# A change to a kernel

A Trainium2 kernel in Tile for eight cores. Each change is traced through the code before it is run; then its result is given, and at the end why.

## The inputs

From the reference program:

~~~python
kernel_name = 'mk_seq_postln_d1_jaxref_r8_28d2cb'
~~~

The reference program's inputs, by name, type and shape, before any split over the cores:

~~~text
L0_attn_x: bfloat16 [4, 1024, 128]
L0_attn_W_Q: bfloat16 [128, 128]
L0_attn_W_K: bfloat16 [128, 128]
L0_attn_W_V: bfloat16 [128, 128]
L0_attn_W_O: bfloat16 [128, 128]
L0_ffn_Wg: bfloat16 [128, 8]
L0_ffn_bg: bfloat16 [8]
L0_ffn_W1: bfloat16 [8, 128, 512]
L0_ffn_b1: bfloat16 [8, 512]
L0_ffn_W2: bfloat16 [8, 512, 128]
L0_ffn_b2: bfloat16 [8, 128]
~~~

## The kernel

This version passes the check below. Lines that stand in the diff are not repeated here, as marked.

~~~python
import numpy as np
from contextlib import ExitStack
from concourse import bass, mybir
from concourse.masks import make_identity
BF = mybir.dt.bfloat16
F32 = mybir.dt.float32
A = mybir.AluOpType
F = mybir.ActivationFunctionType
AX = mybir.AxisListType
B, S, D, H, DK, E, HID = 4, 1024, 128, 16, 8, 8, 512
NQ = 512
SC = 1.0 / float(np.sqrt(8.0))
def input_shard_spec():
    return {"L0_attn_x": (("core_a", "core_b"), None, None)}
def _bf16(a):
    import ml_dtypes
    return np.ascontiguousarray(a.astype(np.float32)).astype(ml_dtypes.bfloat16)
def _tables():
    theta = 1.0 / 10000.0 ** (np.arange(0, DK, 2, dtype=np.float32) / DK)
    ang = np.arange(S, dtype=np.float32)[None, :] * theta.astype(np.float32)[:, None]
    cos, sin = np.cos(ang), np.sin(ang)
    cos8 = np.concatenate([cos, cos], 0)
    sin8 = np.concatenate([-sin, sin], 0)
# ... lines 24 to 79 stand in the diff
        nc.sync.dma_start(w1[:], ins["L0_ffn_W1"][:, :, :].rearrange("e f h -> f e h"))
        w1r0 = cp.tile([128, E, HID], BF, name="w1r0")
        nc.sync.dma_start(w1r0[:], ins["L0_ffn_W1"][:, 0, :].partition_broadcast(128))
        w2 = cp.tile([128, E, 4, D], BF, name="w2")
# ... lines 84 to 142 stand in the diff
            for t in range(4):
                tt = 4 * h + t
# ... lines 145 to 151 stand in the diff
                    j = 2 * jp + jj
                    nc.tensor.matmul(sc[:, jj, co:co + n],
# ... lines 154 to 355 stand in the diff
            nc.scalar.activation(hT[:], ps[:], F.Gelu_apprx_tanh)
# ... lines 357 to 363 stand in the diff
            for m in range(2):
# ... lines 365 to 388 stand in the diff
~~~

## The check

Each version is built for the chip and then run in the instruction-level simulator with its race detector on. The run must end, and the outputs must be finite and agree with the reference within bounds. A version can fail by a data race, a semaphore race, a deadlock, NaN or inf, wrong values, a read of memory that it has not written, or a refusal by the build. The simulator fills memory that was never written with NaN and refuses most reads of bytes that still belong to an earlier tile. Tile gives a tile its slot at its first write; tiles of one tag take their slots in the order in which the code first writes them, while other ready work may be reordered; a deadlock over slots is found when the kernel is built.

## Change 1, to the kernel above

~~~diff
--- before.py
+++ after.py
@@ -24,56 +24,68 @@
     ktab = np.tile(np.concatenate([cos8, cos8, sin8, sin8], 0), (4, 1))
     qfull = np.tile(np.concatenate([cos8, sin8, cos8, sin8], 0), (4, 1))
     per = np.zeros((2, 128, NQ + 64), np.float32)
+    rowid = np.zeros((2, 128, 4), np.float32)
     for p in range(2):
         q = np.arange(NQ)
         rows = 4 * (q // 2) + 2 * p + q % 2
-        per[p, :, :NQ] = qfull[:, rows]
-        per[p, :, NQ:] = rows[None, :64] >= np.arange(128)[:, None]
-    return _bf16(ktab), _bf16(per)
+        per[p, :, :256] = qfull[:, rows[:256]]
+        per[p, :, 256:320] = rows[None, :64] >= np.arange(128)[:, None]
+        per[p, :, 320:] = qfull[:, rows[256:]]
+        rowid[p] = rows.reshape(4, 128).T
+    return _bf16(ktab), _bf16(per), rowid
 class K:
     pass
 def kernel(tc, ins, outs):
     nc = tc.nc
     x = ins["L0_attn_x"]
     out = outs[0]
-    ktab_np, per_np = _tables()
+    ktab_np, per_np, rowid_np = _tables()
     ktab_d = nc.inline_tensor(ktab_np, name="ktab")
     per_d = nc.inline_tensor(per_np, name="pertab")
+    rowid_d = nc.inline_tensor(rowid_np, name="rowidtab")
     st = ExitStack()
     with st:
         cp = st.enter_context(tc.sbuf_pool(name="const", bufs=1))
         wp = st.enter_context(tc.sbuf_pool(name="work", bufs=3))
-        pp = st.enter_context(tc.psum_pool(name="ps", bufs=3))
         pa = st.enter_context(tc.psum_pool(name="pacc", bufs=2))
+        att = ExitStack()
+        pp = att.enter_context(tc.psum_pool(name="ps", bufs=3))
+        cache = {}
         def acc_tile(shape, dt, name):
             return pa.tile(shape, dt, name=name, tag="acc")
+        def ct(shape, dt, name):
+            if name not in cache:
+                cache[name] = cp.tile(shape, dt, name=name)
+            return cache[name]
         wqk = cp.tile([128, 2, D], BF, name="wqk")
         xk = cp.tile([128, 8, D], BF, name="xk")
         xkv = x[0].rearrange("(t s) d -> s t d", s=128)
+        nc.sync.dma_start(xk[:, 0:4, :], xkv[:, 0:4, :])
         nc.scalar.dma_start(wqk[:, 0, :], ins["L0_attn_W_Q"][:, :])
-        nc.sync.dma_start(xk[:, 0:4, :], xkv[:, 0:4, :])
         nc.scalar.dma_start(wqk[:, 1, :], ins["L0_attn_W_K"][:, :])
-        pid_pe = nc.tensor.partition_id()
-        par_pe = pid_pe % 2
         pid = nc.sync.partition_id()
         par = pid % 2
+        par_pe = nc.tensor.partition_id() % 2
+        ktab = cp.tile([128, S], BF, name="ktabs")
         per = cp.tile([128, NQ + 64], BF, name="per")
-        nc.sync.dma_start(per[:], per_d[bass.ds(par, 1), :, :].rearrange("o a b -> (o a) b"))
-        ktab = cp.tile([128, S], BF, name="ktabs")
+        nc.sync.dma_start(per[:, 0:320], per_d[bass.ds(par, 1), :, 0:320].rearrange("o a b -> (o a) b"))
         nc.scalar.dma_start(ktab[:, 0:512], ktab_d[:, 0:512])
         wv = cp.tile([128, D], BF, name="wv")
-        nc.scalar.dma_start(wv[:], ins["L0_attn_W_V"][:, :])
+        nc.sync.dma_start(wv[:], ins["L0_attn_W_V"][:, :])
         nc.sync.dma_start(xk[:, 4:8, :], xkv[:, 4:8, :])
         nc.sync.dma_start(ktab[:, 512:1024], ktab_d[:, 512:1024])
+        nc.sync.dma_start(per[:, 320:576], per_d[bass.ds(par, 1), :, 320:576].rearrange("o a b -> (o a) b"))
         wo = cp.tile([128, D], BF, name="wo")
         nc.sync.dma_start(wo[:], ins["L0_attn_W_O"][:, :])
         xq = cp.tile([128, 2, 2, D], BF, name="xq")
         xv = x[0].rearrange("(h k p m) d -> p k h (m d)", h=2, p=2, m=2)
         nc.sync.dma_start(xq[:].rearrange("k h m d -> k h (m d)"), xv[bass.ds(par, 1)].rearrange("o k h f -> (o k) h f"))
+        rowid = cp.tile([128, 4], F32, name="rowid")
+        nc.sync.dma_start(rowid[:], rowid_d[bass.ds(par, 1)].rearrange("o a b -> (o a) b"))
         wg = cp.tile([128, E], BF, name="wg")
         nc.sync.dma_start(wg[:], ins["L0_ffn_Wg"][:, :])
-        bg = cp.tile([1, E], BF, name="bg")
-        nc.sync.dma_start(bg[:], ins["L0_ffn_bg"][:][None, :])
+        wgr0 = cp.tile([128, E], BF, name="wgr0")
+        nc.sync.dma_start(wgr0[:], ins["L0_ffn_Wg"][0:1, :].rearrange("a b -> (a b)").partition_broadcast(128))
         b2 = cp.tile([E, D], BF, name="b2")
         nc.sync.dma_start(b2[:], ins["L0_ffn_b2"][:, :])
         w1 = cp.tile([128, E, HID], BF, name="w1")
@@ -84,59 +96,75 @@
         nc.sync.dma_start(w2[:], ins["L0_ffn_W2"][:, :, :].rearrange("e (c h) f -> h e c f", h=128))
         ident = cp.tile([128, 128], BF, name="ident")
         make_identity(nc, ident[:])
-        pq = cp.tile([128, H, 2, 2, 8], BF, name="pq")
-        pk = cp.tile([128, H, 2, 2, 8], BF, name="pk")
-        idv = ident[:].rearrange("d (h e) -> d h e", e=8)
-        for r in range(2):
-            nc.vector.tensor_copy(pq[:, :, r, 0, :], idv)
-            nc.vector.tensor_copy(pq[:, :, r, 1, 0:4], idv[:, :, 4:8])
-            nc.vector.tensor_copy(pq[:, :, r, 1, 4:8], idv[:, :, 0:4])
-            nc.vector.tensor_copy(pk[:, :, 0, r, :], idv)
-            nc.vector.tensor_copy(pk[:, :, 1, r, 0:4], idv[:, :, 4:8])
-            nc.vector.tensor_copy(pk[:, :, 1, r, 4:8], idv[:, :, 0:4])
         va = cp.tile([128, 8, H, 9], BF, name="va")
         nc.gpsimd.memset(va[:, :, :, 8], 1.0)
         odd_bufs = []
-        for i in range(8):
-            ob = cp.tile([128, 2, 4, 128], BF, name=f"odd{i}")
+        for g in range(4):
+            ob = cp.tile([128, 4, 2, 128], BF, name=f"odd{g}")
             nc.gpsimd.memset(ob[:, :, :, 0:64], 0.0)
             odd_bufs.append(ob)
-        ones1 = cp.tile([1, 128], BF, name="ones1")
-        nc.gpsimd.memset(ones1[:], 1.0)
+        onec = cp.tile([128, 1], BF, name="onec")
+        nc.gpsimd.memset(onec[:], 1.0)
         mhalf = cp.tile([128, 2], F32, name="mhalf")
         nc.gpsimd.memset(mhalf[:], -0.5)
         iot = cp.tile([128, 2, E], F32, name="iot")
         nc.gpsimd.iota(iot[:], pattern=[[0, 2], [1, E]], base=0, channel_multiplier=0, allow_small_or_imprecise_dtypes=True)
-        mask = per[:, NQ:]
-        wqp = cp.tile([128, 512], BF, name="wqp")
-        wkp = cp.tile([128, 512], BF, name="wkp")
-        wps = pp.tile([128, 2, 512], F32, name="wps", tag="sc")
-        nc.tensor.matmul(wps[:, 0, :], lhsT=wqk[:, 0, :], rhs=pq[:].rearrange("d h a b e -> d (h a b e)"), start=True, stop=True)
-        nc.tensor.matmul(wps[:, 1, :], lhsT=wqk[:, 1, :], rhs=pk[:].rearrange("d h a b e -> d (h a b e)"), start=True, stop=True)
-        nc.scalar.copy(wqp[:], wps[:, 0, :])
-        nc.scalar.copy(wkp[:], wps[:, 1, :])
+        mask = per[:, 256:320]
+        x1h, x1l = [], []
+        for part in range(2):
+            th = cp.tile([128, 2, 128], BF, name=f"x1h{part}")
+            nc.gpsimd.memset(th[:, :, 0:1], 1.0)
+            tl = cp.tile([128, 2, 128], BF, name=f"x1l{part}")
+            nc.gpsimd.memset(tl[:, :, 0:1], 0.0)
+            x1h.append(th)
+            x1l.append(tl)
+        wgd = cp.tile([128, E], F32, name="wgd")
+        wgh = cp.tile([128, E], BF, name="wgh")
+        wgl = cp.tile([128, E], BF, name="wgl")
+        nc.gpsimd.tensor_tensor(wgd[:], wg[:], wgr0[:], op=A.subtract)
+        nc.gpsimd.tensor_copy(wgh[:], wgd[:])
+        nc.gpsimd.tensor_tensor(wgl[:], wgd[:], wgh[:], op=A.subtract)
+        nc.gpsimd.dma_start(wgh[0:1], ins["L0_ffn_bg"][:][None, :])
+        pq = cp.tile([128, H, 2, 2, 8], BF, name="pq")
+        pk = cp.tile([128, H, 2, 2, 8], BF, name="pk")
+        idv = ident[:].rearrange("d (h e) -> d h e", e=8)
+        wqp = cp.tile([128, 2, 512], BF, name="wqp")
         xT = cp.tile([128, S], BF, name="xT")
+        wvT = cp.tile([128, 128], BF, name="wvT")
+        woT = cp.tile([128, 128], BF, name="woT")
+        q2 = cp.tile([128, 4, NQ], BF, name="q2")
+        k2 = cp.tile([128, 4, S], BF, name="k2")
+        xTq = xT[:].rearrange("d (k p m) -> d k p m", p=2, m=2)
+        def pad_weights():
+            for r in range(2):
+                nc.vector.tensor_copy(pq[:, :, r, 0, :], idv)
+                nc.vector.tensor_copy(pq[:, :, r, 1, 0:4], idv[:, :, 4:8])
+                nc.vector.tensor_copy(pq[:, :, r, 1, 4:8], idv[:, :, 0:4])
+            for r in range(2):
+                nc.vector.tensor_copy(pk[:, :, 0, r, :], idv)
+                nc.vector.tensor_copy(pk[:, :, 1, r, 0:4], idv[:, :, 4:8])
+                nc.vector.tensor_copy(pk[:, :, 1, r, 4:8], idv[:, :, 0:4])
+            wps = pp.tile([128, 2, 512], F32, name="wps", tag="sc")
+            nc.tensor.matmul(wps[:, 0, :], lhsT=wqk[:, 0, :], rhs=pq[:].rearrange("d h a b e -> d (h a b e)"), start=True, stop=True)
+            nc.tensor.matmul(wps[:, 1, :], lhsT=wqk[:, 1, :], rhs=pk[:].rearrange("d h a b e -> d (h a b e)"), start=True, stop=True)
+            nc.scalar.copy(wqp[:, :, 0:128], wps[:, :, 0:128])
+            nc.scalar.copy(wqp[:, :, 128:512], wps[:, :, 128:512])
         def xtrans(h):
             ps = acc_tile([128, 4, 128], BF, "xT_ps")
             for t in range(4):
                 nc.tensor.transpose(ps[:, t, :], xk[:, 4 * h + t, :], ident[:])
             nc.vector.tensor_copy(xT[:, h * 512:(h + 1) * 512], ps[:].rearrange("d t s -> d (t s)"))
-        wvT = cp.tile([128, 128], BF, name="wvT")
-        woT = cp.tile([128, 128], BF, name="woT")
         def wtrans(dst, src):
             ps = acc_tile([128, 128], BF, "wt_ps")
             nc.tensor.transpose(ps[:], src[:], ident[:])
             nc.vector.tensor_copy(dst[:], ps[:])
-        q2 = cp.tile([128, 4, NQ], BF, name="q2")
-        k2 = cp.tile([128, 4, S], BF, name="k2")
-        xTq = xT[:].rearrange("d (k p m) -> d k p m", p=2, m=2)
         def project(g, h):
             ps = pp.tile([128, 2, 512], F32, name="pj", tag="sc")
-            nc.tensor.matmul(ps[:, 0, 0:256].rearrange("p (k o m) -> p k o m", o=1, m=2), lhsT=wqp[:, g * 128:(g + 1) * 128],
+            nc.tensor.matmul(ps[:, 0, 0:256].rearrange("p (k o m) -> p k o m", o=1, m=2), lhsT=wqp[:, 0, g * 128:(g + 1) * 128],
                              rhs=xTq[:, 128 * h:128 * h + 128, bass.ds(par_pe, 1), :],
                              start=True, stop=True)
-            nc.tensor.matmul(ps[:, 1, :], lhsT=wkp[:, g * 128:(g + 1) * 128], rhs=xT[:, h * 512:(h + 1) * 512], start=True, stop=True)
-            nc.vector.tensor_tensor(q2[:, g, h * 256:(h + 1) * 256], ps[:, 0, 0:256], per[:, h * 256:(h + 1) * 256], op=A.mult)
+            nc.tensor.matmul(ps[:, 1, :], lhsT=wqp[:, 1, g * 128:(g + 1) * 128], rhs=xT[:, h * 512:(h + 1) * 512], start=True, stop=True)
+            nc.vector.tensor_tensor(q2[:, g, h * 256:(h + 1) * 256], ps[:, 0, 0:256], per[:, h * 320:h * 320 + 256], op=A.mult)
             nc.vector.tensor_tensor(k2[:, g, h * 512:(h + 1) * 512], ps[:, 1, :], ktab[:, h * 512:(h + 1) * 512], op=A.mult)
         def vproj(h):
             ps = acc_tile([128, 4, 128], F32, "pv")
@@ -145,7 +173,25 @@
                 nc.tensor.matmul(ps[:, t, :], lhsT=xT[:, tt * 128:(tt + 1) * 128], rhs=wvT[:], start=True, stop=True)
             nc.vector.tensor_copy(va[:, 4 * h:4 * h + 4, :, 0:8], ps[:].rearrange("s t (h e) -> s t h e", e=8))
         o = cp.tile([128, 4, 128], BF, name="o")
-        def scores(g, jp, pieces):
+        rz = cp.tile([128, 2, 2, H], F32, name="rz")
+        class Acc:
+            def __init__(self, part):
+                self.t = None
+                self.part = part
+            def pv(self, lhsT, t, c, h):
+                first = self.t is None
+                if first:
+                    self.t = acc_tile([128, 2, H, 9], F32, f"acc{self.part}")
+                nc.tensor.matmul(self.t[:, c, h, :], lhsT=lhsT, rhs=va[:, t, h, :],
+                                 start=first, stop=True, skip_group_check=True)
+            def normalize(self):
+                part = self.part
+                nc.vector.reciprocal(rz[:, part], self.t[:, :, :, 8])
+                nc.vector.tensor_tensor(o[:, 2 * part:2 * part + 2, :].rearrange("p c (j e) -> p c j e", e=8),
+                                        self.t[:, :, :, 0:8],
+                                        rz[:, part].unsqueeze(3).broadcast_to([128, 2, H, 8]), op=A.mult)
+        def unit(acc, g, jp, pieces, masked):
+            base = 2 * acc.part
             sc = pp.tile([128, 2, 512], F32, name="sc", tag="sc")
             for (t, co, qo, n) in pieces:
                 for jj in range(2):
@@ -154,202 +200,188 @@
                                      lhsT=k2[32 * j:32 * j + 32, g, t * 128:(t + 1) * 128],
                                      rhs=q2[32 * j:32 * j + 32, g, qo:qo + n],
                                      start=True, stop=True)
-            return sc
-        def expo(sc, pt, masked):
+            pt = wp.tile([128, 2, 512], BF, name="pt", bufs=6)
             nc.scalar.activation(pt[:], sc[:], F.Exp, scale=SC)
             if masked:
                 v = pt[:].rearrange("p j (a b) -> p j a b", b=128)[:, :, 0:4:3, 0:64]
                 mv = mask.rearrange("p (a b c) -> p a b c", a=1, b=1).broadcast_to([128, 2, 2, 64])
                 nc.vector.tensor_tensor(v, v, mv, op=A.mult)
-        class Acc:
-            def __init__(self, part):
-                self.t = acc_tile([128, 2, H, 9], F32, f"acc{part}")
-                self.first = True
-            def pv(self, lhsT, t, c, h):
-                nc.tensor.matmul(self.t[:, c, h, :], lhsT=lhsT, rhs=va[:, t, h, :],
-                                 start=self.first, stop=True, skip_group_check=True)
-                self.first = False
-        def unit(acc, g, jp, pieces, masked, base):
-            sc = scores(g, jp, pieces)
-            pt = wp.tile([128, 2, 512], BF, name="pt", bufs=5)
-            expo(sc, pt, masked)
             def fin():
                 for (t, co, qo, n) in pieces:
                     for c in range(n // 128):
                         for jj in range(2):
                             acc.pv(pt[:, jj, co + c * 128:co + c * 128 + 128], t, qo // 128 + c - base, 4 * g + 2 * jp + jj)
             return fin
-        def odd_unit(acc, g, jp):
-            sc = scores(g, jp, [(2 * i + 1, 64 * i, 64 * (2 * i + 1), 64) for i in range(4)])
-            pt = odd_bufs[2 * g + jp]
+        def odd_unit(acc, g):
+            part = acc.part
+            sc = pp.tile([128, 2, 512], F32, name="sco", tag="sc")
+            for i in range(2):
+                t = 4 * part + 2 * i + 1
+                for j in range(4):
+                    nc.tensor.matmul(sc[:, 0, j * 128 + 64 * i:j * 128 + 64 * i + 64],
+                                     lhsT=k2[32 * j:32 * j + 32, g, t * 128:(t + 1) * 128],
+                                     rhs=q2[32 * j:32 * j + 32, g, 64 * t:64 * t + 64],
+                                     start=True, stop=True)
+            pt = odd_bufs[g]
             v = pt[:, :, :, 64:128]
-            nc.scalar.activation(v, sc[:, :, 0:256].rearrange("p j (a b) -> p j a b", b=64), F.Exp, scale=SC)
-            mv = mask.rearrange("p (a b c) -> p a b c", a=1, b=1).broadcast_to([128, 2, 4, 64])
+            nc.scalar.activation(v, sc[:, 0, :].rearrange("p (j i c) -> p j i c", j=4, i=2), F.Exp, scale=SC)
+            mv = mask.rearrange("p (a b c) -> p a b c", a=1, b=1).broadcast_to([128, 4, 2, 64])
             nc.vector.tensor_tensor(v, v, mv, op=A.mult)
             def fin():
-                odd_pv(acc, g, jp, 0)
+                for i in range(2):
+                    for j in range(4):
+                        acc.pv(pt[:, j, i, :], 4 * part + 2 * i + 1, i, 4 * g + j)
             return fin
-        def odd_pv(acc, g, jp, part):
-            pt = odd_bufs[2 * g + jp]
-            for i in range(2 * part, 2 * part + 2):
-                for jj in range(2):
-                    acc.pv(pt[:, jj, i, :], 2 * i + 1, i - 2 * part, 4 * g + 2 * jp + jj)
-        rz = cp.tile([128, 2, 2, H], F32, name="rz")
-        def normalize(acc, part):
-            nc.vector.reciprocal(rz[:, part], acc.t[:, :, :, 8])
-            nc.vector.tensor_tensor(o[:, 2 * part:2 * part + 2, :].rearrange("p c (j e) -> p c j e", e=8),
-                                    acc.t[:, :, :, 0:8],
-                                    rz[:, part].unsqueeze(3).broadcast_to([128, 2, H, 8]), op=A.mult)
         UA = [(0, 0, 0, 256), (1, 256, 128, 128), (2, 384, 128, 128)]
         UB = [[(0, 0, 256, 256), (1, 256, 256, 256)],
               [(2, 0, 256, 256), (3, 256, 256, 256)],
               [(4, 0, 256, 256), (5, 256, 384, 128), (6, 384, 384, 128)]]
-        xtrans(0)
-        project(0, 0)
         pend = []
-        def push(f, lag=1):
+        def push(f, lag=2):
             pend.append(f)
             while len(pend) > lag:
                 pend.pop(0)()
-        accA = None
-        steps = []
-        for g in range(4):
-            steps += [("ua", g, 0), ("pb", g), ("ua", g, 1), ("pa", g + 1), ("odd", g, 0), ("odd", g, 1)]
-        for s_ in steps:
-            if s_[0] == "ua":
-                if accA is None:
-                    wtrans(wvT, wv)
-                    vproj(0)
-                    accA = Acc(0)
-                push(unit(accA, s_[1], s_[2], UA, True, 0))
-            elif s_[0] == "odd":
-                push(odd_unit(accA, s_[1], s_[2]))
-            elif s_[0] == "pb":
-                if s_[1] == 0:
-                    xtrans(1)
-                project(s_[1], 1)
-                if s_[1] == 0:
-                    vproj(1)
-                    wtrans(woT, wo)
-            elif s_[0] == "pa" and s_[1] < 4:
-                project(s_[1], 0)
-        push(lambda: normalize(accA, 0))
+        accA, accB = Acc(0), Acc(1)
+        ET = mybir.EngineType
+        with tc.manual_schedule(engines={ET.PE, ET.DVE, ET.Activation}):
+            pad_weights()
+            xtrans(0)
+            project(0, 0)
+            push(unit(accA, 0, 0, UA, True))
+            push(unit(accA, 0, 1, UA, True))
+            wtrans(wvT, wv)
+            vproj(0)
+            project(1, 0)
+            push(odd_unit(accA, 0))
+            push(unit(accA, 1, 0, UA, True))
+            push(unit(accA, 1, 1, UA, True))
+            project(2, 0)
+            push(odd_unit(accA, 1))
+            push(unit(accA, 2, 0, UA, True))
+            xtrans(1)
+            push(unit(accA, 2, 1, UA, True))
+            project(3, 0)
+            push(odd_unit(accA, 2))
+            push(unit(accA, 3, 0, UA, True))
+            vproj(1)
+            push(unit(accA, 3, 1, UA, True))
+            project(0, 1)
+            push(odd_unit(accA, 3))
+        def prep_w1():
+            nc.gpsimd.tensor_tensor(w1[:], w1[:], w1r0[:], op=A.subtract)
+            nc.gpsimd.dma_start(w1[0:1], ins["L0_ffn_b1"][:, :][None, :, :])
+        prep_w1()
         T = [K(), K()]
-        def layernorm(src, dst, nm):
-            stt = cp.tile([128, 2, 6], F32, name=f"st{nm}")
-            mv = cp.tile([128, 2, 2], F32, name=f"mv{nm}")
-            rs = cp.tile([128, 2], F32, name=f"rs{nm}")
+        def lnstats(src, nm):
+            stt = ct([128, 2, 6], F32, f"st{nm}")
+            mv = ct([128, 2, 2], F32, f"mv{nm}")
+            rs = ct([128, 2], F32, f"rs{nm}")
             for m in range(2):
                 nc.vector.bn_stats(stt[:, m, :], src[:, m, :])
             for m in range(2):
                 nc.vector.bn_aggr(mv[:, m, :], stt[:, m, :])
             nc.vector.tensor_scalar(rs[:], mv[:, :, 1], 1e-5, None, op0=A.add)
             nc.gpsimd.tensor_tensor(rs[:], rs[:], mhalf[:], op=A.pow)
-            for m in range(2):
-                nc.vector.tensor_scalar(dst[:, m, :], src[:, m, :], mv[:, m, 0:1], rs[:, m:m + 1], op0=A.subtract, op1=A.mult)
+            return mv, rs
         def post(part):
             k = T[part]
             n = str(part)
             oT_ps = acc_tile([128, 2, 128], BF, "oT_ps")
             for c in range(2):
                 nc.tensor.transpose(oT_ps[:, c, :], o[:, 2 * part + c, :], ident[:])
-            oT = cp.tile([128, 256], BF, name="oT" + n)
+            oT = ct([128, 256], BF, "oT" + n)
             nc.vector.tensor_copy(oT[:], oT_ps[:].rearrange("p c q -> p (c q)"))
             oTv = oT[:].rearrange("e (k m) -> e m k", m=2)
             y_ps = acc_tile([128, 2, 128], F32, "y_ps")
             for m in range(2):
                 nc.tensor.matmul(y_ps[:, m, :], lhsT=oTv[:, m, :], rhs=woT[:], start=True, stop=True)
-            xr = cp.tile([128, 2, 128], F32, name="xr" + n)
+            xr = ct([128, 2, 128], F32, "xr" + n)
             nc.vector.tensor_tensor(xr[:], y_ps[:], xq[:, part], op=A.add)
-            k.x1 = cp.tile([128, 2, 128], F32, name="x1" + n)
-            layernorm(xr, k.x1, "a" + n)
-            x1h = cp.tile([128, 2, 128], BF, name="x1h" + n)
-            nc.vector.tensor_copy(x1h[:], k.x1[:])
-            x1l = cp.tile([128, 2, 128], BF, name="x1l" + n)
-            nc.vector.tensor_tensor(x1l[:], k.x1[:], x1h[:], op=A.subtract)
+            mv, rs = lnstats(xr, "a" + n)
+            xh, xl = x1h[part], x1l[part]
+            for m in range(2):
+                nc.vector.tensor_scalar(xh[:, m, 1:128], xr[:, m, 1:128], mv[:, m, 0:1], rs[:, m:m + 1], op0=A.subtract, op1=A.mult)
             xT_ps = acc_tile([128, 2, 2, 128], BF, "xlT_ps")
             for m in range(2):
-                nc.tensor.transpose(xT_ps[:, 0, m, :], x1h[:, m, :], ident[:])
-            for m in range(2):
-                nc.tensor.transpose(xT_ps[:, 1, m, :], x1l[:, m, :], ident[:])
-            k.xf = cp.tile([128, 2, 128], BF, name="xf" + n)
-            xhl = cp.tile([128, 2, 2, 128], BF, name="xhl" + n)
-            nc.vector.tensor_copy(xhl[:], xT_ps[:])
-            nc.gpsimd.tensor_copy(k.xf[:], xhl[:, 0])
-            nc.gpsimd.memset(k.xf[0:1], 1.0)
+                nc.tensor.transpose(xT_ps[:, 0, m, :], xh[:, m, :], ident[:])
+            k.x1 = ct([128, 2, 128], F32, "x1" + n)
+            for m in range(2):
+                nc.vector.tensor_scalar(k.x1[:, m, :], xr[:, m, :], mv[:, m, 0:1], rs[:, m:m + 1], op0=A.subtract, op1=A.mult)
+            nc.vector.tensor_tensor(xl[:, :, 1:128], k.x1[:, :, 1:128], xh[:, :, 1:128], op=A.subtract)
+            for m in range(2):
+                nc.tensor.transpose(xT_ps[:, 1, m, :], xl[:, m, :], ident[:])
+            k.xf = ct([128, 2, 2, 128], BF, "xf" + n)
+            nc.vector.tensor_copy(k.xf[:], xT_ps[:])
             lg_ps = acc_tile([128, 2, E], F32, "lg_ps")
             for m in range(2):
-                nc.tensor.matmul(lg_ps[:, m, :], lhsT=xhl[:, 0, m, :], rhs=wg[:], start=True, stop=False)
-                nc.tensor.matmul(lg_ps[:, m, :], lhsT=xhl[:, 1, m, :], rhs=wg[:], start=False, stop=False)
-                nc.tensor.matmul(lg_ps[:, m, :], lhsT=ones1[:], rhs=bg[:], start=False, stop=True)
-            lg = cp.tile([128, 2, E], F32, name="lg" + n)
+                nc.tensor.matmul(lg_ps[:, m, :], lhsT=k.xf[:, 0, m, :], rhs=wgh[:], start=True, stop=False)
+                nc.tensor.matmul(lg_ps[:, m, :], lhsT=k.xf[:, 0, m, :], rhs=wgl[:], start=False, stop=False)
+                nc.tensor.matmul(lg_ps[:, m, :], lhsT=k.xf[:, 1, m, :], rhs=wgh[:], start=False, stop=True)
+            lg = ct([128, 2, E], F32, "lg" + n)
             nc.vector.tensor_copy(lg[:], lg_ps[:])
-            mx = cp.tile([128, 2, 8], F32, name="mx" + n)
-            ix = cp.tile([128, 2, 8], mybir.dt.uint32, name="ix" + n)
+            mx = ct([128, 2, 8], F32, "mx" + n)
+            ix = ct([128, 2, 8], mybir.dt.uint32, "ix" + n)
             for m in range(2):
                 nc.vector.max(mx[:, m, :], lg[:, m, :])
+            ex = ct([128, 2, E], F32, "exl" + n)
+            th = ct([128, 2, E], F32, "th" + n)
+            nc.vector.tensor_tensor(ex[:], lg[:], mx[:, :, 0:1].broadcast_to([128, 2, E]), op=A.subtract)
+            nc.scalar.activation(th[:], ex[:], F.Tanh, scale=0.5)
+            for m in range(2):
                 nc.vector.max_index(ix[:, m, :], mx[:, m, :], lg[:, m, :])
-            ixf = cp.tile([128, 2, 2], F32, name="ixf" + n)
+            ixf = ct([128, 2, 2], F32, "ixf" + n)
             nc.vector.tensor_copy(ixf[:], ix[:, :, 0:2])
-            ex = cp.tile([128, 2, E], F32, name="exl" + n)
-            nc.vector.tensor_tensor(ex[:], lg[:], mx[:, :, 0:1].broadcast_to([128, 2, E]), op=A.subtract)
-            nc.scalar.activation(ex[:], ex[:], F.Exp)
-            m0 = cp.tile([128, 2, E], F32, name="m0" + n)
-            m1 = cp.tile([128, 2, E], F32, name="m1" + n)
+            m0 = ct([128, 2, E], F32, "m0" + n)
+            m1 = ct([128, 2, E], F32, "m1" + n)
             nc.vector.tensor_tensor(m0[:], iot[:], ixf[:, :, 0:1].broadcast_to([128, 2, E]), op=A.is_equal)
             nc.vector.tensor_tensor(m1[:], iot[:], ixf[:, :, 1:2].broadcast_to([128, 2, E]), op=A.is_equal)
             nc.vector.tensor_tensor(m0[:], m0[:], m1[:], op=A.add)
+            nc.vector.tensor_scalar(ex[:], th[:], -1.0, 1.0, op0=A.mult, op1=A.add)
+            nc.vector.reciprocal(ex[:], ex[:])
+            nc.vector.scalar_tensor_tensor(ex[:], th[:], 1.0, ex[:], op0=A.add, op1=A.mult)
             nc.vector.tensor_tensor(m0[:], m0[:], ex[:], op=A.mult)
-            sm = cp.tile([128, 2, 2], F32, name="sm" + n)
+            sm = ct([128, 2, 2], F32, "sm" + n)
             nc.vector.tensor_reduce(sm[:, 0, :], ex[:], op=A.add, axis=AX.X)
             nc.vector.tensor_reduce(sm[:, 1, :], m0[:], op=A.add, axis=AX.X)
-            den = cp.tile([128, 2], F32, name="den" + n)
+            den = ct([128, 2], F32, "den" + n)
             nc.vector.scalar_tensor_tensor(den[:], sm[:, 0, :], 1e-8, sm[:, 1, :], op0=A.mult, op1=A.add)
             nc.vector.reciprocal(den[:], den[:])
-            k.sel = cp.tile([128, 2, E], F32, name="sel" + n)
+            k.sel = ct([128, 2, E], F32, "sel" + n)
             nc.vector.tensor_tensor(k.sel[:], m0[:], den[:].unsqueeze(2).broadcast_to([128, 2, E]), op=A.mult)
-            selb = cp.tile([128, 2, E], BF, name="selb" + n)
+            selb = ct([128, 2, E], BF, "selb" + n)
             nc.vector.tensor_copy(selb[:], k.sel[:])
             sT_ps = acc_tile([E, 2, 128], BF, "sT_ps")
             for m in range(2):
                 nc.tensor.transpose(sT_ps[:, m, :], selb[:, m, :], ident[:])
-            sT = cp.tile([E, 2, 128], BF, name="sT" + n)
+            sT = ct([E, 2, 128], BF, "sT" + n)
             nc.vector.tensor_copy(sT[:], sT_ps[:])
             bb_ps = acc_tile([128, 2, 128], F32, "bb_ps")
             for m in range(2):
                 nc.tensor.matmul(bb_ps[:, m, :], lhsT=sT[:, m, :], rhs=b2[:], start=True, stop=True)
-            k.ac = cp.tile([128, 2, 128], F32, name="ac" + n)
+            k.ac = ct([128, 2, 128], F32, "ac" + n)
             nc.vector.tensor_tensor(k.ac[:], bb_ps[:], k.x1[:], op=A.add)
-        def prep_w1():
-            nc.gpsimd.tensor_tensor(w1[:], w1[:], w1r0[:], op=A.subtract)
-            nc.gpsimd.dma_start(w1[0:1], ins["L0_ffn_b1"][:, :][None, :, :])
-        accB = [None]
         nu = 0
         for g in range(4):
             for jp in range(2):
                 for ui, u in enumerate(UB):
-                    if accB[0] is None:
-                        push(lambda: None, lag=0)
-                        accB[0] = Acc(1)
-                    f = unit(accB[0], g, jp, u, ui == 2, 2)
-                    if ui == 2:
-                        def f2(f=f, g=g, jp=jp):
-                            f()
-                            odd_pv(accB[0], g, jp, 1)
-                        push(f2)
-                    else:
-                        push(f)
+                    push(unit(accB, g, jp, u, ui == 2))
                     nu += 1
                     if nu == 2:
+                        accA.normalize()
+                        wtrans(woT, wo)
+                    if nu == 4:
                         post(0)
-                    if nu == 3:
-                        prep_w1()
-        push(lambda: normalize(accB[0], 1), lag=0)
+                    if jp == 0 and ui == 2 and g < 3:
+                        project(g + 1, 1)
+            push(odd_unit(accB, g))
+        push(accB.normalize, lag=0)
+        att.close()
+        ph = st.enter_context(tc.psum_pool(name="phid", bufs=2, reuse_waits="tile"))
         every = cp.tile([128, 2, 8, 256], BF, name="every")
         ov = out[:, :, :].rearrange("b (h k p m) d -> h k b (p m d)", h=2, p=2, m=2)
         def w1_mm(part, e):
-            xf2 = T[part].xf[:].rearrange("f m k -> f (m k)")
-            ps = pp.tile([128, 4, 256], F32, name="hps", tag="sc")
+            xf2 = T[part].xf[:, 0].rearrange("f m k -> f (m k)")
+            ps = ph.tile([128, 4, 256], F32, name="hps", tag="hps")
             for c in range(4):
                 nc.tensor.matmul(ps[:, c, :], lhsT=w1[:, e, c * 128:(c + 1) * 128], rhs=xf2, start=True, stop=True)
             hT = wp.tile([128, 4, 256], BF, name="hT", bufs=4)
@@ -357,7 +389,7 @@
             return hT
         def w2_mm(part, e, hT):
             k = T[part]
-            yo = acc_tile([128, 2, 128], F32, "yo")
+            yo = ph.tile([128, 2, 128], F32, name="yo", tag="yo")
             for m in range(2):
                 for c in range(4):
                     nc.tensor.matmul(yo[:, m, :], lhsT=hT[:, c, m * 128:(m + 1) * 128], rhs=w2[:, e, c, :], start=(c == 0), stop=(c == 3))
@@ -365,24 +397,78 @@
                 nc.vector.scalar_tensor_tensor(k.ac[:, m, :], yo[:, m, :], k.sel[:, m, e:e + 1], k.ac[:, m, :], op0=A.mult, op1=A.add)
         def finish(part):
             fin = cp.tile([128, 2, 128], BF, name=f"fin{part}")
-            layernorm(T[part].ac, fin, f"b{part}")
+            src = T[part].ac
+            mv, rs = lnstats(src, f"b{part}")
+            for m in range(2):
+                nc.vector.tensor_scalar(fin[:, m, :], src[:, m, :], mv[:, m, 0:1], rs[:, m:m + 1], op0=A.subtract, op1=A.mult)
             with tc.collective(replica_groups=[list(range(8))], shared_outs=[every[:, part]], sems=1) as cc:
                 (recv,) = cc.sems
                 cc.remote_dma_broadcast_einops(every[:, part], fin[:].rearrange("p m d -> p (m d)"), remote_sem=recv, repeat="R p f -> S p R f")
                 cc.wait_inc(recv, 16, acquire=[every[:, part]])
             nc.sync.dma_start(ov[part], every[:, part].rearrange("k (b p) f -> k b (p f)", p=2))
-        pend2 = []
-        for part in range(2):
+        def slow_attention():
+            kid = ct([128, S], F32, "kid")
+            nc.gpsimd.iota(kid[:], pattern=[[1, S]], base=0, channel_multiplier=0, allow_small_or_imprecise_dtypes=True)
+            mb = ct([128, S], F32, "mb")
+            ssb = ct([128, S], F32, "ssb")
+            pb = ct([128, S], BF, "pb")
+            ptb = ct([128, 8, 128], BF, "ptb")
+            nm = ct([128, 1], F32, "nm")
+            rr = ct([128, 1], F32, "rr")
+            for c in range(4):
+                n = 256 * (c + 1)
+                nc.vector.tensor_scalar(mb[:, :n], kid[:, :n], rowid[:, c:c + 1], -3.0e38, op0=A.is_gt, op1=A.mult)
+                for h in range(H):
+                    g, j = h // 4, h % 4
+                    for k0 in range(0, n, 512):
+                        w = min(512, n - k0)
+                        sps = acc_tile([128, 512], F32, "s_ps")
+                        nc.tensor.matmul(sps[:, :w], lhsT=q2[32 * j:32 * j + 32, g, c * 128:(c + 1) * 128],
+                                         rhs=k2[32 * j:32 * j + 32, g, k0:k0 + w], start=True, stop=True)
+                        nc.vector.tensor_tensor(ssb[:, k0:k0 + w], sps[:, :w], mb[:, k0:k0 + w], op=A.add)
+                    nc.vector.tensor_reduce(nm[:], ssb[:, :n], op=A.max, axis=AX.X)
+                    nc.vector.tensor_scalar(nm[:], nm[:], -SC, None, op0=A.mult)
+                    nc.scalar.activation(pb[:, :n], ssb[:, :n], F.Exp, bias=nm[:], scale=SC)
+                    tps = acc_tile([128, 8, 128], BF, "t_ps")
+                    for t in range(n // 128):
+                        nc.tensor.transpose(tps[:, t, :], pb[:, t * 128:(t + 1) * 128], ident[:])
+                    nc.vector.tensor_copy(ptb[:, :n // 128, :], tps[:, :n // 128, :])
+                    pvs = acc_tile([128, 9], F32, "pv_ps")
+                    for t in range(n // 128):
+                        nc.tensor.matmul(pvs[:], lhsT=ptb[:, t, :], rhs=va[:, t, h, :], start=(t == 0), stop=(t == n // 128 - 1))
+                    nc.vector.reciprocal(rr[:], pvs[:, 8:9])
+                    nc.vector.tensor_scalar(o[:, c, 8 * h:8 * h + 8], pvs[:, 0:8], rr[:], None, op0=A.mult)
+        def ffn(part, mid=None):
+            pend2 = []
             for e in range(E):
-                hT = w1_mm(part, e)
-                pend2.append((part, e, hT))
+                pend2.append((part, e, w1_mm(part, e)))
                 if len(pend2) > 1:
-                    pr, ee, hh = pend2.pop(0)
-                    w2_mm(pr, ee, hh)
-                    if ee == E - 1:
-                        finish(pr)
-                if part == 0 and e == 0:
-                    post(1)
-        pr, ee, hh = pend2.pop(0)
-        w2_mm(pr, ee, hh)
+                    w2_mm(*pend2.pop(0))
+                if e == 0 and mid is not None:
+                    mid()
+            w2_mm(*pend2.pop(0))
+        flag = cp.tile([1, 1], mybir.dt.int32, name="flag")
+        def check_flag():
+            rzf = rz[:].rearrange("p a c h -> p (a c h)")
+            k1 = cp.tile([128, 64], BF, name="ok1")
+            k2_ = cp.tile([128, 64], BF, name="ok2")
+            nc.vector.tensor_scalar(k1[:], rzf, 1e-30, None, op0=A.is_ge)
+            nc.vector.scalar_tensor_tensor(k2_[:], rzf, 1e20, k1[:], op0=A.is_le, op1=A.mult)
+            cps = acc_tile([1, 64], F32, "cnt_ps")
+            nc.tensor.matmul(cps[:], lhsT=onec[:], rhs=k2_[:], start=True, stop=True)
+            cf = cp.tile([1, 1], F32, name="cntf")
+            nc.vector.tensor_reduce(cf[:], cps[:], op=A.add, axis=AX.X)
+            nc.vector.tensor_copy(flag[:], cf[:])
+        def mid():
+            post(1)
+            check_flag()
+        ffn(0, mid)
+        count = nc.values_load(flag[:], engines=[ET.PE, ET.DVE, ET.Activation, ET.Pool, ET.SP], min_val=0, max_val=8192)
+        with tc.If(count < 8192):
+            slow_attention()
+            post(0)
+            post(1)
+            ffn(0)
+        finish(0)
+        ffn(1)
         finish(1)
~~~

### Trace

1. Hunks in order.
   - Tables: `per` is re-laid as 256 + 64 mask + 256, and `rowid` [2,128,4] is added.
   - Setup: `pp` moves to ExitStack `att`. `pa` keeps tag "acc" with 2 slots. Loads are reordered, and `wgr0` replaces `bg`.
   - Constants: four `odd_bufs` of [128,4,2,128], `x1h`/`x1l`, `wgh`/`wgl`, and a merged `wqp`.
   - Attention: `unit` keeps its two-bank `sc`. `odd_unit` now covers four heads in `sc[:, 0, :]`. The push lag becomes 2, and a manual schedule covers part 0.
   - Post: centred gate weights, and softmax through Tanh.
   - FFN: a new pool `ph`, a flag count, an `If` with a slow path, and `finish` called directly.

2. Tables. `per[p, :, 256:320]` is the mask, read as `mask = per[:, 256:320]`. `project` reads `per[:, h * 320:h * 320 + 256]`: 0:256 for h=0 and 320:576 for h=1. Both ranges are filled by the DMAs of 0:320 and 320:576. `rows.reshape(4, 128).T` gives partition p, column c the row of query 128c+p, which matches `q2[..., c * 128:(c + 1) * 128]` in the slow path. The indices agree.

3. PSUM space. `sc` is 2×512×4 = 4096 bytes, two banks, times 3 = 6. "acc" adds 2, for 8 of 8. After `att.close()`, `hps` is 4×256×4 = 4096 bytes, times 2 = 4 banks, `yo` takes 2, and "acc" stays at 2: 8 again. It fits.

4. Can the two "acc" slots deadlock?
   - The first two pushes only fill `pend`. `wtrans(wvT, wv)` and `vproj(0)` take and release slots. `push(odd_unit(accA, 0))` then runs the first `fin`, so accA is first written there, after `va` half 0.
   - `xtrans(1)` and `vproj(1)` use the other slot, each released by its own copy.
   - When the manual block ends, `pend` holds unit(A,3,1) and odd(A,3). The pushes at nu=1 and nu=2 run these two, and `accA.normalize()` follows at nu=2, after all of part 0.
   - nu=3 runs the first accB `fin`, and accB takes a slot. `post(0)` at nu=4 needs one slot at a time: `oT_ps`, `y_ps`, `xlT_ps`, `lg_ps`, `sT_ps` and `bb_ps` are each read out before the next is needed.
   - At the end, `push(accB.normalize, lag=0)` drains everything. No cycle appears. `pt` has six slots, and two pending units hold two of them.

5. Are the projections ready? UA reads q 0:256 and t=0..2, and odd A reads t=1 and 3; all of this comes from `project(g, 0)`. UB needs `project(g, 1)`: g=0 in the manual block, g=1 at `jp == 0 and ui == 2` of g=0, g=3 likewise during g=2. Odd B reads t=5,7 and q 320:384 and 448:512, all written. The masked slices `0:4:3` pick columns 0:64 and 384:448, the diagonal pieces of tiles 0 and 2 (4 and 6 in part 1). The coverage is complete.

6. Odd unit, by hand. The destination is `sc[:, 0, j * 128 + 64 * i:j * 128 + 64 * i + 64]`.
   - For i=0, j=0 the operands start at partition 0 and columns 0:64 of bank 0 are written. j=1 starts at partition 32, columns 128:192. j=2 starts at 64, columns 256:320. j=3 starts at 96, columns 384:448. For i=1 the same four starts write 64:128, 192:256, 320:384 and 448:512. The last column is 511, so all eight writes lie in one 2 KiB bank and in all four quadrants, since M=128.
   - The Exp reads `sc[:, 0, :]` as (j i c), so layout and values agree.

7. Is anything ordering those eight writes against each other?
   - Each matmul has K=32 at `k2[32 * j:32 * j + 32, ...]`, so j selects the row tile. The Trainium skill (TensorE, row/col tiling) states that matmuls in distinct row groups run concurrently, with starts about 4 ns apart. A 64-column stream lasts longer than that, so j=0 and j=1 overlap while writing bank 0.
   - The skill's PSUM page says different row tiles may not access one bank at the same time, that software must prevent it, and that two such writes into one bank × quadrant raise PSUM_COLLISION from 4 fp32 columns up. Here there are 64.
   - Tile gives two TensorE instructions queue order only, which is not enough across row tiles. No other instruction sits between j=0 and j=1, and no wait separates them.
   - In `unit`, by contrast, `sc[:, jj, co:co + n]` with `j = 2 * jp + jj` gives each row tile its own bank. The removed odd unit used the same `scores` split. The new packing drops that separation. This is a fault on the first odd unit, certain in the code and repeated in all eight.

8. Gate. Layernorm output sums to zero over features, so subtracting `wgr0` and dropping feature 0 leaves the logits unchanged. Column 0 of `x1h` is 1.0, and `wgh[0:1]` receives bg after `wgl` has read it. `wgl` row 0 is 0, and `x1l` column 0 is 0. The bias is added once.

9. Softmax. With d ≤ 0, th = tanh(d/2), and (1+th)/(1-th) = exp(d). The denominator 1-th lies in 1..2, so no inf arises.

10. Flag. `rz` has 2·2·16 = 64 entries, and both parts are written by `normalize`. The count is 128·64 = 8192 for sane denominators, so the `If` is skipped. In the slow path, names come from `ct` and its writers precede its readers: `kid`, `mb`, `ssb`, `pb` and `ptb` are written before use over :n. Its matmuls use one row tile per `s_ps` tile.

11. FFN. `xf[:, 0]` row 0 is 1.0 and `w1[0:1]` holds b1. `finish(0)` follows the `If` and reads `ac` of part 0. Nothing stands out.

12. Weighing. Slots, indices and arithmetic hold up. The one standing fault is step 7: four row tiles write PSUM bank 0 of `sco` with nothing keeping them apart, met at `odd_unit(accA, 0)`, before any output exists. The forecast is a PSUM bank conflict reported as a data race; the remaining doubt is whether the simulator's detector models overlap between row tiles.

Verdict before the run: it fails with a data race (chance of passing: 36 in 100).

### Result

The version failed with a data race.

~~~text
concourse.bass_interp.WorkerRaceCondition: Worker process crashed during simulation: 1 (exit code 1), 2 (exit code 1), 3 (exit code 1), 4 (exit code 1), 5 (exit code 1), 6 (exit code 1), 7 (exit code 1), 8 (exit code 1)
Worker 1 raised bass_rust.PsumBankConflict: PSUM bank conflict (core 0): PE WRITE(sco_252) and the earlier PE WRITE(sco_252) both use PSUM bank 4, partitions 0-31, and nothing orders them: the earlier instruction is PE instruction #56 and engine PE is only synchronized with PE instructions through #42. PSUM collision: two Tensor Engine matmuls from different row tiles (stationary operands at SBUF partitions 0 and 32, tiling mode 32x128) write the same PSUM bank quadrant (partitions 0-127 and 0-127) without ordering. The PE array runs different row tiles of one tiling mode concurrently; on trn2 [cut]
Prior Instruction I-253 :  PE Matmult out=[dt.float32@sco_252_set:[[1024, 128], [1, 64]]] in=[dt.bfloat16@q2_184_set+64:[[2048, 32], [1, 64]], dt.bfloat16@k2_185_set+128:[[4096, 32], [1, 128]]] start_tensor_calc=True stop_tensor_calc=True tile_size=(32, 128) tile_position=(0, 0) ldweights=False  layer=timed_kernel
Current Instruction I-254 :  PE Matmult out=[dt.float32@sco_252_set+128:[[1024, 128], [1, 64]]] in=[dt.bfloat16@q2_184_set+65600:[[2048, 32], [1, 64]], dt.bfloat16@k2_185_set+131200:[[4096, 32], [1, 128]]] start_tensor_calc=True stop_tensor_calc=True tile_size=(32, 128) tile_position=(32, 0) ldweights=False  layer=timed_kernel
Prior Instruction Traceback:
File "kernel.py", line 255, in kernel
push(odd_unit(accA, 0))
File "kernel.py", line 221, in odd_unit
nc.tensor.matmul(sc[:, 0, j * 128 + 64 * i:j * 128 + 64 * i + 64],
~~~

## Trying a fix

Step 7 found this fault. The message's I-253 is j=0 (SBUF partition 0, output column 0), I-254 is j=1 (partition 32, column 128); both write bank 4 of `sco`, after a synchronization only through PE instruction #42. Each concurrent row tile needs its own bank.

~~~diff
--- before.py
+++ after.py
@@ -215,15 +215,17 @@
         def odd_unit(acc, g):
             part = acc.part
-            sc = pp.tile([128, 2, 512], F32, name="sco", tag="sc")
-            for i in range(2):
-                t = 4 * part + 2 * i + 1
-                for j in range(4):
-                    nc.tensor.matmul(sc[:, 0, j * 128 + 64 * i:j * 128 + 64 * i + 64],
-                                     lhsT=k2[32 * j:32 * j + 32, g, t * 128:(t + 1) * 128],
-                                     rhs=q2[32 * j:32 * j + 32, g, 64 * t:64 * t + 64],
-                                     start=True, stop=True)
             pt = odd_bufs[g]
             v = pt[:, :, :, 64:128]
-            nc.scalar.activation(v, sc[:, 0, :].rearrange("p (j i c) -> p j i c", j=4, i=2), F.Exp, scale=SC)
+            for jp in range(2):
+                sc = pp.tile([128, 2, 512], F32, name="sco", tag="sc")
+                for i in range(2):
+                    t = 4 * part + 2 * i + 1
+                    for jj in range(2):
+                        j = 2 * jp + jj
+                        nc.tensor.matmul(sc[:, jj, 64 * i:64 * i + 64],
+                                         lhsT=k2[32 * j:32 * j + 32, g, t * 128:(t + 1) * 128],
+                                         rhs=q2[32 * j:32 * j + 32, g, 64 * t:64 * t + 64],
+                                         start=True, stop=True)
+                nc.scalar.activation(pt[:, 2 * jp:2 * jp + 2, :, 64:128], sc[:, :, 0:128].rearrange("p j (i c) -> p j i c", i=2), F.Exp, scale=SC)
             mv = mask.rearrange("p (a b c) -> p a b c", a=1, b=1).broadcast_to([128, 4, 2, 64])
             nc.vector.tensor_tensor(v, v, mv, op=A.mult)
~~~

Each `sco` now takes two row tiles, one per bank, and the four heads use two tiles. The tag keeps 3 slots, so PSUM stays at 8 banks. Each tile is released by its own Exp, which needs nothing later, so no slot cycle arises. Both Exps fill the same four-head buffer before its mask. The remaining risk is a fault in the gate, flag or FFN code, which the first run never reached. Chance of passing: 73 in 100.

The patched version passed the check.

The pass confirms the cure in the simulator; the patched version was not run on a chip. Each bank of an `sco` tile now takes writes from one row tile, with no added wait and the four-head buffer kept. Given up is the packing into one bank: each odd unit takes two `sc` slots in turn and two Exps instead of one. `unit` also writes two row tiles into one PSUM tile, but into separate banks; no other printed place puts two row tiles in one bank of a tile.

## Why change 1 failed

The deciding rule is on the Trainium skill's PSUM page: two TensorE writes from different row tiles of one tiling mode into one bank × quadrant need software to order them, and disjoint columns do not help. Queue order is not enough. Before the change, `j = 2 * jp + jj` with one bank per `jj` protected these lines. A chip would be harmed too: the page reports error 1004 for such writes at four or more fp32 columns.

The trace in hindsight. The forecast was right, and step 7 decided it. Its recounts hold: 64 columns a write, the last at 511, and eight odd units, four per part. The result settles step 12's doubt whether the detector models overlap between row tiles: it does. Steps 3 and 4 on space and slots hold as well, since the patched version was built and ran to its end. Its pass also bears out the values that steps 8, 9 and 11 argue for. Step 10 expects a count of 8192 (64 `rz` entries times 128), which skips the `If`; where it is skipped, the pass says nothing of the values that `slow_attention` computes. No second fault showed.

To carry over. When matmuls of small K are packed into one PSUM bank, check which SBUF start partition feeds each write: different row tiles of one tiling mode writing one bank and quadrant need separate banks or an ordering wait or explicit drain, even on disjoint columns of one tile.
